# A change to a kernel

A Trainium2 kernel in raw Bass for eight cores. Each change is traced through the code before it is run; then its result is given, and at the end why.

## The inputs

From the reference program:

~~~python
kernel_name = 'mk_prb_d1_jaxref_2048_d8fb3e'
~~~

The reference program's inputs, by name, type and shape, before any split over the cores:

~~~text
L0_attn_q: float32 [4, 4096, 2048]
L0_attn_W_q: float32 [2048, 2048]
L0_attn_W_k: float32 [2048, 2048]
L0_attn_W_v: float32 [2048, 2048]
L0_attn_W_o: float32 [2048, 2048]
L0_ffn_w1: float32 [8192, 2048]
L0_ffn_b1: float32 [8192]
L0_ffn_ln_g: float32 [8192]
L0_ffn_ln_b: float32 [8192]
L0_ffn_w2: float32 [2048, 8192]
L0_ffn_b2: float32 [2048]
~~~

## The kernel

This version passes the check below. Parts that the changes do not touch are left out, as marked.

~~~python
import math
from contextlib import ExitStack
import numpy as np
import concourse.bass as bass
import concourse.mybir as mybir
from concourse.bass_utils import run_bass_kernel_spmd
F32 = mybir.dt.float32
BF16 = mybir.dt.bfloat16
FP8 = mybir.dt.float8e4
U8 = mybir.dt.uint8
AF = mybir.ActivationFunctionType
ALU = mybir.AluOpType
AX = mybir.AxisListType
MAGIC = 12582912.0
NEGBIG = -1.0e9
EPS = 1e-5
D = 2048
KV = 4096
OWN = 2048
INNER = 8192
DC = 16
NT = 32
NO = 16
SCALE = 1.0 / math.sqrt(D)
PE, DVE, ACT, POOL, SP = "pe", "dve", "act", "pool", "sp"
ENGS = (PE, DVE, ACT, POOL, SP)
class Prog:
    def __init__(self):
        self.nc = bass.Bass("TRN2", target_bir_lowering=False)
        self.q = {e: [] for e in ENGS}
        self.sems = {}
        self.cnt = {}
        self.passed = {e: {} for e in ENGS}
        self.phase = "0"
        self.dma_open = {}
        self.nbar = 0
    def sem(self, name):
        if name not in self.sems:
            self.sems[name] = self.nc.alloc_semaphore(name=name)
            self.cnt[name] = 0
        return self.sems[name]
    def bump(self, name, k):
        self.sem(name)
        self.cnt[name] += k
        return (name, self.cnt[name])
    def wait(self, eng, *toks):
        need = {}
        for t in toks:
            if t is not None and t[1] > need.get(t[0], 0):
                need[t[0]] = t[1]
        for name, v in need.items():
            if self.passed[eng].get(name, 0) < v:
                self.passed[eng][name] = v
                s = self.sem(name)
                self.q[eng].append(lambda e, s=s, v=v: e.wait_ge(s, v))
    def put(self, eng, fn, waits, sig=True):
        self.wait(eng, *waits)
        if not sig:
            self.q[eng].append(fn)
            return None
        tok = self.bump(f"{eng}_{self.phase}", 1)
        s = self.sems[tok[0]]
        self.q[eng].append(lambda e: fn(e).then_inc(s, 1))
        return tok
    def flush(self):
        todo = self.q
        self.q = {e: [] for e in ENGS}
        def run(items):
            def body(eng):
                for fn in items:
                    fn(eng)
            return body
# ... lines 73 to 77 left out
    def barrier(self, keep=()):
        for name, v in list(self.dma_open.items()):
            if name not in keep:
                self.wait(SP, (name, v))
                del self.dma_open[name]
        self.nbar += 1
        s, v = self.sem("bar"), 5 * self.nbar
        def stop(e):
            e.drain()
            e.nop().then_inc(s, 1)
            e.wait_ge(s, v)
        for eng in ENGS:
            self.q[eng].append(stop)
        self.flush()
    def dma(self, eng, slot, out, in_, *waits):
        self.wait(eng, *waits)
        tok = self.bump(slot, 16)
        self.dma_open[slot] = tok[1]
        s = self.sems[slot]
        self.q[eng].append(lambda e: e.dma_start(out=out, in_=in_).then_inc(s, 16))
        return tok
    def mm(self, out, lhsT, rhs, start, stop, *waits, sig=False):
        return self.put(PE, lambda e: e.matmul(out, lhsT, rhs, start=start, stop=stop), waits, sig)
    def tr(self, out, in_, ident, *waits, sig=False):
        return self.put(PE, lambda e: e.transpose(out, in_, ident), waits, sig)
    def act(self, out, in_, func, *waits, scale=1.0, bias=0.0, acc=None):
        return self.put(ACT, lambda e: e.activation(out, in_, func, bias=bias, scale=scale,
                                                    accum_out=acc), waits)
    def sgn8(self, out, in_, bias, *waits):
        return self.put(ACT, lambda e: e.activation(out, in_, AF.Sign, bias=bias, saturate=False),
                        waits)
    def acp(self, out, in_, *waits):
        return self.put(ACT, lambda e: e.copy(out, in_), waits)
    def vcp(self, out, in_, *waits):
        return self.put(DVE, lambda e: e.tensor_copy(out, in_), waits)
    def ts(self, out, in_, s1, s2, o1, o2, *waits):
        return self.put(DVE, lambda e: e.tensor_scalar(out, in_, s1, s2, o1, o2), waits)
    def ts1(self, out, in_, s1, o1, *waits):
        return self.put(DVE, lambda e: e.tensor_scalar(out, in_, s1, None, o1), waits)
    def tt(self, out, a, b, op, *waits):
        return self.put(DVE, lambda e: e.tensor_tensor(out, a, b, op), waits)
    def stt(self, out, a, s, b, o1, o2, *waits):
        return self.put(DVE, lambda e: e.scalar_tensor_tensor(out, a, s, b, o1, o2), waits)
    def red(self, out, in_, op, *waits, absv=False, neg=False):
        return self.put(DVE, lambda e: e.tensor_reduce(out, in_, axis=AX.X, op=op, negate=neg,
                                                       apply_absolute_value=absv), waits)
    def gtt(self, out, a, b, op, *waits):
        return self.put(POOL, lambda e: e.tensor_tensor(out, a, b, op), waits)
    def rcp(self, out, in_, *waits):
        return self.put(DVE, lambda e: e.reciprocal(out, in_), waits)
KB = 1024
R1, R2, R3, R4, BG, END = 0, 64 * KB, 136 * KB, 168 * KB, 186 * KB, 204 * KB
class Build(Prog):
    def declare(self):
        nc = self.nc
        def din(name, shape):
            return nc.dram_tensor(name, shape, F32, kind="ExternalInput").ap()
        def scr(name, shape, dt):
            return nc.dram_tensor(name, shape, dt, kind="Internal").ap()
# ... lines 137 to 146 left out
        self.b2_in = din("b2_in", [128, D])
# ... lines 148 to 150 left out
        self.y = nc.dram_tensor("y", [OWN, D], F32, kind="ExternalOutput").ap()
# ... lines 152 to 155 left out
        self.wq_scr = [scr("w1q_scr", [32, 128, 4096], FP8), scr("w2q_scr", [32, 128, 4096], FP8)]
        self.base_scr = scr("base_scr", [NO, 128, D], F32)
    def at(self, name, cols, dt, off):
        return self.nc.alloc_sbuf_tensor_at(name, [128, cols], dt, offset=self.org + off).ap()
    def banks(self, st, names, dts=None):
        out = []
        for n in names:
            dt = BF16 if n.startswith("T") else F32
            out.append(st.enter_context(self.nc.psum_tensor(n, [128, 1024 if dt == BF16 else 512],
                                                            dt)).ap())
        return out
    def init(self, st):
        nc = self.nc
        self.org = (nc.sbuf_base + 31) // 32 * 32
        off = [0]
        def const(name, cols, dt):
            size = cols * (2 if dt == BF16 else 4)
            t = self.at(name, cols, dt, off[0])
            off[0] += (size + 31) // 32 * 32
            return t
        self.ident = const("ident", 128, BF16)
        self.mask = const("mask", 256, F32)
        self.onesf = const("onesf", 128, F32)
# ... lines 179 to 185 left out
        self.RS = const("RS", 32, F32)
        self.NB = const("NB", 32, F32)
        self.QS = const("QS", 16, F32)
        self.BST = [const(f"BST{i}", 24, F32) for i in range(2)]
        self.DQ = const("DQ", 16, F32)
        self.D2 = const("D2", 16, F32)
        self.HS = [const(f"HS{i}", 32, F32) for i in range(2)]
        assert off[0] <= 3904
        self.org += 3904
        assert self.org + END <= nc.sbuf_usable_end
        self.WS = [self.at(f"WS{i}", 1024, F32, BG + 4 * KB * i) for i in range(4)]
        self.WS += [self.at(f"WS{4 + i}", 1024, F32, R4 + o * KB) for i, o in enumerate((8, 12, 4, 8))]
        self.O8 = [self.at(f"O8_{i}", 2048, FP8, o) for i, o in enumerate((BG + 16 * KB, R4 + 2 * KB))]
        identf = self.at("identf", 128, F32, R4)
        a = self.dma(SP, "i0", identf, self.ident_in)
        b = self.dma(SP, "i1", self.mask, self.mask_in)
        self.phase = "k"
        self.put(DVE, lambda e: e.memset(self.eps, EPS), ())
        self.put(DVE, lambda e: e.memset(self.nmag, -MAGIC), ())
        self.put(DVE, lambda e: e.memset(self.onesf, 1.0), ())
        self.c_tok = self.vcp(self.ident, identf, a, b)
        for eng in (ACT, PE, SP):
            self.wait(eng, self.c_tok)
    def tick(self, rate):
        self.due += rate
        while self.due >= 1.0:
            self.due -= 1.0
            if self.bg_n < self.bg_max:
                next(self.bg, None)
    def mean(self, wi):
        m = self.wm[wi]
        t = self.red(m[:, 3:4], self.absacc, ALU.add, self.stat_tok)
        t = self.mm(self.mean_ps[:, 0:1], self.onesf, m[:, 3:4], True, True, t, *self.mean_w, sig=True)
        t = self.ts(m[:, 0:1], self.mean_ps[:, 0:1], 1.0 / (D * INNER), 1e-5, ALU.mult, ALU.max, t)
        self.mean_rd = t
        self.mean_tok = self.rcp(m[:, 1:2], m[:, 0:1], t)
    def background(self):
        units = [(k, wi, u) for wi in range(2) for k in "sq" for u in range(128)]
        src = (self.w1_in, self.w2_in)
        ld, d, sto, in_buf = {}, {}, {}, {}
        self.loaded = 0
        ENG = {ACT: "a", POOL: "p", SP: "s"}
        self.wq_tok = [[[] for _ in range(32)] for _ in range(2)]
        self.bg_end = []
        def refill():
            while self.spare and self.loaded < len(units):
                n = self.loaded
                self.loaded += 1
                b, toks = self.spare.pop(0)
                _, wi, u = units[n]
                in_buf[n] = b
                ld[n] = self.dma(self.bg_eng, f"wl{ENG[self.bg_eng]}{b}", self.WS[b],
                                 src[wi][u // 2][:, (u % 2) * 1024:(u % 2 + 1) * 1024], *toks)
        def release(n, t):
            b = in_buf[n]
            if b in self.retire:
                self.retire.remove(b)
                self.retired[b] = t
            else:
                self.spare.append((b, (t,)))
            refill()
        def sign(n):
            _, wi, u = units[n]
            b = u // 2 % 2
            t = self.sgn8(self.O8[b][:, u % 2 * 1024:(u % 2 + 1) * 1024], self.WS[in_buf[n]], self.nmag,
                          d[n], sto.get(b), *self.o8_w)
            self.o8_w = ()
            release(n, t)
            if u % 2:
                sto[b] = self.dma(self.bg_eng, f"wst{ENG[self.bg_eng]}{b}",
                                  self.wq_scr[wi][u // 4][:, b * 2048:(b + 1) * 2048].bitcast(U8),
                                  self.O8[b].bitcast(U8), t)
                self.wq_tok[wi][u // 4].append(sto[b])
            self.bg_end = [t, *sto.values()]
        refill()
        yield
        for n, (kind, wi, u) in enumerate(units):
            if kind == "s":
                if u == 0 and n:
                    sign(n - 1)
                w = self.WS[in_buf[n]]
                t = self.act(w, w, AF.Abs, ld[n], acc=self.absacc[:, u:u + 1])
                release(n, t)
                self.stat_tok = t
            else:
                if u == 0:
                    self.mean(wi)
                w = self.WS[in_buf[n]]
                d[n] = self.ts(w, w, self.wm[wi][:, 1:2], MAGIC, ALU.mult, ALU.add, ld[n],
                               self.mean_tok)
                if u:
                    sign(n - 1)
            self.bg_n = n + 1
            yield
        sign(len(units) - 1)
    def phase_kq(self):
        st = ExitStack()
        W = [self.at(f"WKQ{j}", 4096, BF16, R2 + 8 * KB * j) for j in range(8)]
        T1 = [self.at("RT1a", 1024, F32, R2 + 64 * KB), self.at("RT1b", 1024, F32, R1 + 56 * KB)]
        T2 = [self.at("RT2a", 1024, F32, R2 + 68 * KB), self.at("RT2b", 1024, F32, R1 + 60 * KB)]
        XT = [self.at(f"XT{i}", 8192, BF16, R3 + 16 * KB * i) for i in range(2)]
        XA = [self.at(f"XA{i}", D, F32, R1 + 8 * KB * i) for i in range(4)]
        XN = [self.at(f"XN{i}", D, BF16, R1 + (32 + 4 * i) * KB) for i in range(3)]
        XQ = self.at("XQ", D, BF16, R1 + 44 * KB)
        XQT = [self.at(f"XQT{i}", D, BF16, R1 + (48 + 4 * i) * KB) for i in range(2)]
        TR = [self.at(f"TR{i}", 1024, F32, R4 + 4 * KB * i) for i in range(3)]
        KO = [self.at(f"KO{i}", 1024, BF16, R4 + (12 + 2 * i) * KB) for i in range(3)]
        self.QT = [self.at(f"QT{g}", 8192, BF16, R1 + 16 * KB * g) for g in range(4)]
        KP = [st.enter_context(self.nc.psum_tensor(f"KP{i}", [128, 1024], F32)).ap()
              for i in range(3)]
        TP = self.banks(st, ["TP0", "TP1"])
        MV, SD, RS, NB, QS = self.MV, self.SD, self.RS, self.NB, self.QS
# ... lines 298 to 302 left out
        pair_t, rope_mul, rope_t, ko_st, tr_ld, w_ld, xo_ld = {}, {}, {}, {}, {}, {}, {}
        own = lambda t: t % 2 == 0
        def load(t):
            if t < NT:
                xa_ld[t] = self.dma(SP, f"xa{t % 4}", XA[t % 4], self.x_in[t], xa_free.get(t - 4))
        def step_a(t):
            x = XA[t % 4]
            bst = self.BST[t % 2]
            for c in range(4):
                s = self.put(DVE, lambda e, c=c: e.bn_stats(bst[:, 6 * c:6 * c + 6],
                                                            x[:, 512 * c:512 * c + 512]),
                             (xa_ld[t],) if c == 0 else ())
            aggr[t] = self.put(DVE, lambda e: e.bn_aggr(MV[:, 2 * t:2 * t + 2], bst), (s,))
            rs_t[t] = self.act(SD[:, t:t + 1], MV[:, 2 * t + 1:2 * t + 2], AF.Sqrt, aggr[t],
                               bias=self.eps)
# ... lines 318 to 333 left out
        def step_c(t):
            i = t // 2
            x, q = XA[t % 4], QS[:, 8 * (i % 2):8 * (i % 2) + 8]
            a = self.red(q[:, 2:3], x, ALU.max, t32[t], absv=True)
            r = self.rcp(q[:, 3:4], SD[:, t:t + 1], r2_t[t])
            m = self.ts(self.amax[:, i:i + 1], q[:, 2:3], q[:, 3:4], 1e-5, ALU.mult, ALU.max, a, r)
            v = self.rcp(q[:, 4:5], self.amax[:, i:i + 1], m)
            s = self.ts(q[:, 5:6], q[:, 4:5], q[:, 3:4], 127.0, ALU.mult, ALU.mult, v)
            z = self.ts(x, x, q[:, 5:6], MAGIC, ALU.mult, ALU.add, s, xn_t[t])
            xq_t[t] = self.act(XQ, x, AF.Identity, z, xq_pe[0], bias=self.nmag)
            xa_free[t] = xq_t[t]
            load(t + 4)
        def transposes(src, dst, ready, *w):
            for h in range(2):
                for d in range(8):
                    pe = self.tr(TP[h][:, d * 128:(d + 1) * 128],
                                 src[:, (h * 8 + d) * 128:(h * 8 + d + 1) * 128], self.ident,
                                 ready, tp_free[h], sig=(d == 7))
                tp_free[h] = self.acp(dst[:, h * 1024:(h + 1) * 1024], TP[h], pe, *w)
            return pe, tp_free[1]
        def step_p(t):
            b = t // 4
            dst = XT[b % 2][:, (t % 4) * 2048:(t % 4 + 1) * 2048]
            xn_pe[t], xt_t[t] = transposes(XN[t % 3], dst, xn_t[t], pair_t.get(8 * (b - 2) + 7),
                                           xo_st.get(t - 8))
            if own(t):
                xo_st[t] = self.dma(SP, f"xos{t // 2 % 4}", self.xo_scr[t // 2], dst, xt_t[t])
        def step_q(t):
            i = t // 2
            xq_pe[0], ev = transposes(XQ, XQT[i % 2], xq_t[t], xqt_st.get(i - 2))
            xqt_st[i] = self.dma(SP, f"xqs{i % 2}", self.xq_scr[i], XQT[i % 2], ev)
        def trig(s):
            if s < 96:
                tr_ld[s] = self.dma(SP, f"tr{s % 3}", TR[s % 3], self.tr_in[s], rope_mul.get(s - 3))
        def xo_load(g):
            b = 8 + g
            for z in range(4):
                i = 4 * g + z
                t = 2 * i
                xo_ld[b, z] = self.dma(SP, f"xol{b % 2}{z}", XT[b % 2][:, z * 2048:(z + 1) * 2048],
                                       self.xo_scr[i], xo_st[t], pair_t[8 * (b - 2) + 7],
                                       *(xo_st[4 * (b - 2) + y] for y in (0, 2) if b < 10))
# ... lines 376 to 388 left out
        def rope(s):
# ... lines 390 to 407 left out
            else:
                qo = self.QT[b - 8][:, j * 1024:(j + 1) * 1024]
                gone = ()
                if s == 64:
                    gone = (rope_t[63], xn_pe[31], xq_pe[0], xn_t[31], xq_t[30], xn_st[29], xn_st[30],
                            xn_st[31], xqt_st[14], xqt_st[15])
                self.tt(qo[:, 0:512], t1[:, 0:512], t2[:, 512:1024], ALU.subtract, a, m, *gone)
                rope_t[s] = self.tt(qo[:, 512:1024], t2[:, 0:512], t1[:, 512:1024], ALU.add)
            trig(s + 3)
        for t in range(4):
            load(t)
        for j in range(8):
            w_ld[j, False] = self.dma(POOL, f"wkq{j}", W[j], self.wk_in[j],
                                      xa_ld[3] if j > 1 else None)
        for s in range(3):
            trig(s)
        plan = {}
        for t in range(NT):
            s0 = 2 * t - 11
            plan.setdefault(s0, []).append((step_a, t))
            plan.setdefault(s0 + 1, []).append((step_b, t))
            plan.setdefault(s0 + 2, []).append((step_p, t))
            if own(t):
                plan.setdefault(s0 + 2, []).append((step_c, t))
                plan.setdefault(s0 + 3, []).append((step_q, t))
        for s in range(min(plan), 96):
            if s >= 0:
                pair(s)
            for fn, t in plan.get(s, ()):
                fn(t)
            if s >= 0:
                if s >= 55 and s % 8 == 7 and s // 8 < 10:
                    xo_load(s // 8 - 6)
                rope(s)
            if s == 3:
                next(self.bg)
            elif s > 3:
                self.tick(1.1 if s < 64 else 2.0)
        while self.bg_n < 128:
            next(self.bg)
        self.pair_t, self.rope_t, self.ko_st, self.xn_st, self.xqt_st = pair_t, rope_t, ko_st, xn_st, xqt_st
        e = [rope_mul[93], rope_mul[94], rope_mul[95]]
        self.bank = [e[0], e[0], e[1], e[1], e[2], e[2], tp_free[0], tp_free[1]]
        self.o8_w = (e[0],)
        for b in (4, 5):
            self.spare.append((b, (e[2], ko_st[61], ko_st[62], ko_st[63])))
        st.close()
    def pieces(self):
        order = [("x", 0, q) for q in range(8)]
        order += [("x", e, q) for e in (1, 2, 3) for q in (6, 7, 5, 4, 3, 2, 1, 0)]
        order += [("v", v, 0) for v in range(16)]
        order += [("o", e, q) for e in range(4) for q in range(4)]
        self.order = order[::-1]
        self.U = [self.at(f"U{i}", 2048, BF16, R3 + 4 * KB * i) for i in range(8)]
        self.u_at, self.u_ld = {}, {}
        self.left = {}
    def fetch(self, slot, *waits):
        if not self.order:
            return
        kind, e, q = self.order[-1]
        if kind == "o" and slot > 5:
            self.left[slot] = waits
            return
        p = self.order.pop()
        dst = self.U[slot]
        if kind != "x":
            src = self.wv_in[e] if kind == "v" else self.wo_in[4 * e + q]
            tok = self.dma(POOL, f"uw{slot}", dst, src, *waits)
        else:
            src = self.xn_scr[4 * q:4 * q + 4, :, e * 512:(e + 1) * 512].rearrange("k p c -> p k c")
            dst = dst.rearrange("p (k c) -> p k c", k=4)
            tok = self.dma(SP, f"u{slot}", dst, src, *waits, *(self.xn_st[4 * q + z] for z in range(4)))
        self.u_at[p], self.u_ld[p] = slot, tok
    def phase_att(self):
        self.phase = "a"
        st = ExitStack()
        B = self.banks(st, [f"AT{i}" for i in range(8)])
        bank = self.bank
        QT = self.QT
        KBL = [self.at(f"KB{i}", 8192, BF16, R3 + 16 * KB * i) for i in range(2)]
        po = [0, 6 * KB, 20 * KB, 42 * KB]
        P = [self.at(f"P{g}", (8 * g + 6) * 512, BF16, R2 + po[g]) for g in range(4)]
        NBM, LB, CC = [self.at(n, 128, F32, R4 + 4 * KB + 512 * k)
                       for k, n in enumerate(("NBM", "LB", "CC"))]
        SS = self.at("SS", 64, F32, R4 + 4 * KB + 1536)
        DT = [self.at(f"DT{i}", 128, BF16, R4 + 6 * KB + 256 * i) for i in range(4)]
        self.AXT = self.at("AXT", 16 * 2048, BF16, R1)
        AXT = self.AXT
        s_bank, p_bank = (6, 7, 0, 1), (2, 3)
        kb_ld, kb_pe, exp_t, rc_t, dt_pe, pt_ev = {}, {}, {}, {}, {}, {}
        nS, ndt, nev = [0], [0], [0]
        todo, due = [], []
        self.mean_ps, self.mean_w, self.bg_max, self.bg_eng = B[2], [bank[2]], 512, POOL
        def kload(n):
            deps = [self.ko_st[8 * n + j] for j in range(8)]
            free = (self.pair_t[87], self.pair_t[95])[n] if n < 2 else kb_pe[n - 2]
            kb_ld[n] = self.dma(SP, f"kb{n % 2}", KBL[n % 2], self.kt_scr[n], free, *deps)
        def pdst(i, kb, n):
            g, il = i // 4, i % 4
            if kb <= 2 * g:
                v = P[g][:, kb * 2048:(kb + 1) * 2048].rearrange("p (k c) -> p k c", c=512)
                return v[:, 0:n, il * 128:(il + 1) * 128]
            b = (8 * g + 4) * 512
            v = P[g][:, b:b + 1024].rearrange("p (k c) -> p k c", c=256)
            return v[:, 0:n, (il - 2) * 128:(il - 1) * 128]
        def unit(kb, i):
            g, il = i // 4, i % 4
            w = min(512, 128 * (2 * i + 2) - 512 * kb)
            z = s_bank[nS[0] % 4]
            nS[0] += 1
            S = B[z]
            for d in range(DC):
                c = (d // 2) * 1024 + (d % 2) * 512
                t = self.mm(S[:, 0:w], QT[g][:, c + il * 128:c + il * 128 + 128],
                            KBL[kb % 2][:, c:c + w], d == 0, d == DC - 1,
                            self.rope_t[71 + 8 * g], kb_ld[kb], bank[z], sig=(d == DC - 1))
            kb_pe[kb] = t
            col = i * 8 + kb
            if kb == i // 2:
                off = 256 * i - 512 * kb
                t = self.tt(S[:, off:off + 256], S[:, off:off + 256], self.mask, ALU.add, t)
            t = self.red(NBM[:, col:col + 1], S[:, 0:w], ALU.max, t, neg=True)
            bank[z] = exp_t[i] = self.act(pdst(i, kb, w // 128),
                                          S[:, 0:w].rearrange("p (k c) -> p k c", c=128), AF.Exp, t,
                                          bias=NBM[:, col:col + 1], acc=LB[:, col:col + 1])
        def final(i):
            k, c0, ss = i // 2 + 1, i * 8, SS[:, 4 * i:4 * i + 4]
            a = self.red(ss[:, 0:1], NBM[:, c0:c0 + k], ALU.min, exp_t[i])
            b = self.act(CC[:, c0:c0 + k], NBM[:, c0:c0 + k], AF.Exp, a, scale=-1.0, bias=ss[:, 0:1])
            c = self.tt(LB[:, c0:c0 + k], LB[:, c0:c0 + k], CC[:, c0:c0 + k], ALU.mult, b)
            c = self.red(ss[:, 1:2], LB[:, c0:c0 + k], ALU.add, c)
            c = self.rcp(ss[:, 2:3], ss[:, 1:2], c)
            rc_t[i] = self.ts1(CC[:, c0:c0 + k], CC[:, c0:c0 + k], ss[:, 2:3], ALU.mult, c)
        def ptrans(i):
            for kb in range(i // 2 + 1):
                n = min(4, 2 * i + 2 - 4 * kb)
                m = ndt[0]
                ndt[0] += 1
                dt, z, col = DT[m % 4], p_bank[m % 2], i * 8 + kb
                t = self.ts1(dt, self.ident, CC[:, col:col + 1], ALU.mult, rc_t[i], dt_pe.get(m - 4))
                v = pdst(i, kb, n)
                for k in range(n):
                    dt_pe[m] = self.mm(B[z][:, k * 128:(k + 1) * 128], v[:, k, :], dt, True, True, t,
                                       exp_t[i], bank[z], sig=(k == n - 1))
                src = B[z][:, 0:n * 128].rearrange("p (k c) -> p k c", c=128)
                bank[z] = (self.acp if m % 2 else self.vcp)(v, src, dt_pe[m])
                pt_ev[i, m % 2] = bank[z]
                yield
        def sprinkle(n):
            while n and todo:
                if next(todo[0], todo) is todo:
                    todo.pop(0)
                else:
                    n -= 1
        kload(0)
        kload(1)
        for kb in range(8):
            for i in range(2 * kb, 16):
                unit(kb, i)
                if i < 2 * kb + 2:
                    final(i)
                    due.append((nS[0] + 2, ptrans(i)))
                while due and due[0][0] <= nS[0]:
                    todo.append(due.pop(0)[1])
                sprinkle(1 if kb < 3 else 2 if kb < 6 else 4)
                self.tick(1.45)
                if kb == 0 and i == 0:
                    bank[2] = self.mean_rd
            if kb < 6:
                kload(kb + 2)
        for z in range(8):
            self.fetch(z, kb_pe[6 + z // 4])
        def attx(e, g, idx):
            set_ = ((4, 5, 6, 7), (0, 1, 2, 3))[idx % 2]
            ready = [t for i in range(4 * g, 4 * g + 4) for t in (pt_ev.get((i, 0)), pt_ev.get((i, 1)))]
            kbs = [2 * g, 2 * g + 1] + list(range(2 * g - 1, -1, -1))
            for y, kb in enumerate(kbs):
                p = ("x", e, kb)
                U = self.U[self.u_at[p]]
                for k in range(4):
                    kc = 4 * kb + k
                    off = 128 * max(0, (kc - 8 * g) // 2)
                    if kb <= 2 * g:
                        mov = P[g][:, kc * 512 + off:(kc + 1) * 512]
                    else:
                        c = (8 * g + 4) * 512 + k * 256
                        mov = P[g][:, c + off - 256:c + 256]
                    for d in range(4):
                        stop = y == len(kbs) - 1 and k == 3
                        t = self.mm(B[set_[d]][:, off:512],
                                    U[:, k * 512 + d * 128:k * 512 + (d + 1) * 128], mov,
                                    y == 0 and k == 0, stop, self.u_ld[p], bank[set_[d]], *ready,
                                    sig=(stop or (k == 3 and d == 3)))
                        if stop:
                            dst = AXT[:, (e * 4 + d) * 2048 + g * 512:(e * 4 + d) * 2048 + (g + 1) * 512]
                            bank[set_[d]] = (self.acp if d % 2 else self.vcp)(dst, B[set_[d]], t)
                            self.ax_ev[d % 2] = bank[set_[d]]
                    sprinkle(2)
                if (g == 3 if e == 0 else kb >= 2 * g):
                    self.fetch(self.u_at[p], t)
                self.tick(1.5)
# ... lines 609 to 617 left out
    def phase_ffn(self):
# ... lines 619 to 623 left out
        AXT = self.AXT
        AVT = self.at("AVT", 16 * 2048, BF16, R2)
        H = [self.at(f"H{i}", INNER, F32, R1 + 32 * KB * i) for i in range(2)]
        Q2T = [self.at(f"Q2T{i}", 64 * 256, BF16, R2 + 32 * KB * i) for i in range(2)]
        QB = [self.at(f"QB{i}", 2048, BF16, R2 + (64 + 4 * i) * KB) for i in range(2)]
        JK = self.at("JK", 1024, BF16, R4)
        DQ, D2, HS = self.DQ, self.D2, self.HS
        XQ = [self.at(f"XQF{i}", D, BF16, R4 + (4 + 4 * i) * KB) for i in range(2)]
        B1 = [self.at(f"B1_{i}", 512, F32, R4 + (12 + 2 * i) * KB) for i in range(2)]
        BA = [self.at(f"BA{i}", 512, F32, R4 + 16 * KB + 2 * KB * i) for i in range(2)]
        B2 = self.at("B2", 512, F32, R4 + 16 * KB)
        XR = [self.at(f"XR{i}", 512, F32, o) for i, o in
              enumerate((R2 + 64 * KB, R4 + 12 * KB, R4 + 14 * KB))]
        BS = [self.at(f"BS{i}", 512, F32, R2 + (66 + 2 * i) * KB) for i in range(3)]
        W1A = [self.at(f"W1A{i}", 4096, FP8, o) for i, o in
               enumerate((R2 + 64 * KB, R2 + 68 * KB, R3 + 24 * KB, R3 + 28 * KB))]
        W1B = [self.at(f"W1B{i}", 4096, FP8, BG + 2 * KB + 4 * KB * i) for i in range(4)]
        W2 = [self.at(f"W2_{i}", 4096, FP8, R3 + 4 * KB * i) for i in range(4)]
        GB = [self.at(f"GB{i}", 1024, F32, R3 + (16 + 4 * i) * KB) for i in range(4)]
        NW2 = 4
        f1_free = {0: self.bank[2], 1: self.bank[3]}
        tp_free = [self.bank[0], self.bank[1]]
        yp_free = {z: self.bank[4 + z] for z in range(4)}
        ax_ev = list(self.ax_ev)
        self.mean_ps, self.mean_w = F1[0], [f1_free[0]]
        ny = [0]
        av_pe, av_ev = {}, {}
        w1_ld, w1_pe = {}, {}
        def w1load(k, *w):
            if k < 256:
                buf = (W1A if k < 32 else W1B)[k % 4]
                w1_ld[k] = self.dma(SP, f"w1{k % 4}", buf, self.wq_scr[0][k % 32],
                                    w1_pe.get(k - 4) if k % 32 or k > 32 else None,
                                    *self.wq_tok[0][k % 32], *w)
        self.bg_eng = SP
        for v in range(16):
            p = ("v", v, 0)
            U = self.U[self.u_at[p]]
            if v == 13:
                self.retire = {4, 5}
            for g in range(4):
                n = ny[0] % 4
                ny[0] += 1
                for d in range(DC):
                    t = self.mm(YP[n], U[:, d * 128:(d + 1) * 128],
                                AXT[:, d * 2048 + g * 512:d * 2048 + (g + 1) * 512], d == 0,
                                d == DC - 1, self.u_ld[p], *ax_ev, yp_free[n], sig=(d == DC - 1))
                yp_free[n] = av_ev[g] = self.acp(AVT[:, v * 2048 + g * 512:v * 2048 + (g + 1) * 512],
                                                 YP[n], t)
                self.tick(1.45)
            av_pe[v] = t
            self.fetch(self.u_at[p], t)
        f1_free[0] = self.mean_rd
        w1load(0, av_pe[0])
        w1load(1, av_pe[0])
        w1load(2, *self.left[6])
        w1load(3, *self.left[7])
        dq_t = self.ts(DQ, self.amax, self.wm[0][:, 0:1], 1.0 / 127.0, ALU.mult, ALU.mult)
        b1_ld, b1_free, xq_ld, xq_pe = {}, {}, {}, {}
        w2_ld, w2_pe, ba_ld, y_t, y_st = {}, {}, {}, {}, {}
        h_free, hsq = {}, {}
        gb_ld, gb_free, qb_pe = {}, {}, {}
        q2_pe, q2_ev, d2_t, b_st = {}, {}, {}, {}
        nf, nq, nyo = [0], [0], [0]
        jk = [None]
        yorder = [(2 * g + z, e) for g in range(8) for e in range(4) for z in range(2)]
        def xload(i, *w):
            if i < NO:
                xq_ld[i] = self.dma(SP, f"xqf{i % 2}", XQ[i % 2], self.xq_scr[i], xq_pe.get(i - 2),
                                    self.xqt_st[i], *w)
        def w2load(k, *w):
            if k < 256:
                w2_ld[k] = self.dma(SP, f"w2{k % NW2}", W2[k % NW2], self.wq_scr[1][k % 32],
                                    w2_pe.get(k - NW2), *self.wq_tok[1][k % 32], *w)
        def b1load(n, *w):
            if n < 128:
                c = n % 16
                b1_ld[n] = self.dma(POOL, f"b1{n % 2}", B1[n % 2], self.b1_in[:, c * 512:(c + 1) * 512],
                                    b1_free.get(n - 2), *w)
        gbuf = lambda n: 2 + n % 2 if n < 16 else n % 4
        def gbload(n, *w):
            if n < 128:
                c = (n % 16) // 2
                src = (self.g_in, self.be_in)[n % 2][:, c * 1024:(c + 1) * 1024]
                gb_ld[n] = self.dma(POOL, f"gb{gbuf(n)}", GB[gbuf(n)], src, gb_free.get(gbuf(n)), *w)
        def baload(n, *w):
            if n < 64:
                i, e = yorder[n]
                ba_ld[n] = self.dma(POOL, f"ba{n % 2}", BA[n % 2],
                                    self.base_scr[i][:, e * 512:(e + 1) * 512], y_st.get(n - 2),
                                    b_st[i, e], *w)
        def ffn1(g, fill):
            grp = (2 * g, 2 * g + 1)
            for c in range(16):
                n = 16 * g + c
                bk = {i: (2 * n + i) % 2 for i in grp}
                for z in range(2):
                    k = 2 * n + z
                    wbuf = (W1A if k < 32 else W1B)[k % 4]
                    for i in grp:
                        m = bk[i]
                        for d in range(8):
                            dd = 8 * z + d
                            t = self.mm(F1[m], XQ[i % 2][:, dd * 128:(dd + 1) * 128],
                                        wbuf[:, d * 512:(d + 1) * 512], dd == 0, dd == 15,
                                        w1_ld[k], xq_ld[i], f1_free[m], sig=(d == 7))
# ... lines 730 to 755 left out
        def pass2(g):
# ... lines 757 to 808 left out
            def quant(u):
                i, q = units[u]
                hq = H[i % 2][:, q * 2048:(q + 1) * 2048]
                n = nq[0] + u
                a = self.ts(hq, hq, HS[i % 2][:, 27:28], MAGIC, ALU.mult, ALU.add, s_t[i])
                qt[u] = self.ts1(QB[n % 2], hq, MAGIC, ALU.subtract, a, qb_pe.get(n - 2), *self.qb_w)
                self.qb_w = ()
                h_free[i % 2, q] = qt[u]
# ... lines 817 to 819 left out
            for u in range(8):
# ... lines 821 to 823 left out
                for z in range(2):
# ... lines 825 to 829 left out
                    tp_free[z] = self.acp(q2[:, o:o + 8, i % 2, :],
                                          TP[z].rearrange("p (o q) -> p o q", q=128), t,
                                          q2_pe.get(g - 2))
                    q2_ev[g] = tp_free[z]
                    qb_pe[n] = t
                if u < 6:
                    quant(u + 2)
                yield
                if g < 7:
                    yield
            nq[0] += 8
        def ffn2(g, fill):
            at = None
            for e in range(4):
                for rz in range(8):
                    k = 32 * g + 8 * e + rz
                    for t in range(2):
# ... lines 847 to 849 left out
                        for o in range(8):
                            oc = 8 * rz + o
                            pe = self.mm(YP[bk], Q2T[g % 2][:, oc * 256 + t * 128:oc * 256 + t * 128 + 128],
                                         W2[k % NW2][:, o * 512:(o + 1) * 512], oc == 0, oc == 63,
                                         w2_ld[k], q2_ev[g], yp_free[bk], sig=(o == 7))
                        w2_pe[k] = pe
                        if rz == 7:
                            y_t[n] = self.stt(BA[n % 2], YP[bk], D2[:, i:i + 1], BA[n % 2], ALU.mult,
                                              ALU.add, pe, ba_ld[n], d2_t[i])
                            yp_free[bk] = y_t[n]
                            y_st[n] = self.dma(POOL, f"yo{n % 2}",
                                               self.y[i * 128:(i + 1) * 128, e * 512:(e + 1) * 512],
                                               BA[n % 2], y_t[n])
                            baload(n + 2)
                    w2load(k + NW2)
                    if at != "ready" or (g == 6 and 8 * e + rz > 26):
                        at = next(fill, None)
                        if g == 6 and at is None:
                            at = "ready" if 8 * e + rz > 18 else None
            q2_pe[g] = pe
        assert not self.retire
        gone = [self.retired[4], self.retired[5]]
        xload(0, *gone)
        xload(1, *gone)
        b1load(0, *gone)
        b1load(1, *gone)
        def ticks(rate):
            while True:
                self.tick(rate)
                yield
        self.qb_w = ()
        ffn1(0, ticks(0.75))
        f1_end = w1_pe[31]
        xr_ld, xr_free = {}, {}
        cells = [(e, i) for e in range(4) for i in range(NO)]
        def xrload(n, *w):
            if n < 64:
                e, i = cells[n]
                xr_ld[n] = self.dma(SP, f"xr{n % 3}", XR[n % 3],
                                    self.x_in[2 * i][:, e * 512:(e + 1) * 512], xr_free.get(n - 3), *w)
        for n in range(3):
            xrload(n, f1_end, b1_free[15])
        gbload(0, f1_end)
        gbload(1, f1_end)
        self.bg_eng = ACT
        for b in (6, 7):
            self.spare.append((b, (f1_end, *gone)))
        fill = pass2(0)
        normed = False
        b2_ld = self.dma(SP, "b2", B2, self.b2_in[:, 0:512])
        for n, (e, i) in enumerate(cells):
            bk = ny[0] % 4
            ny[0] += 1
            for v in range(16):
                p = ("o", e, v // 4)
                t = self.mm(YP[bk], AVT[:, v * 2048 + i * 128:v * 2048 + i * 128 + 128],
                            self.U[self.u_at[p]][:, (v % 4) * 512:(v % 4 + 1) * 512], v == 0, v == 15,
                            self.u_ld[p], av_ev[i // 4], yp_free[bk], sig=(v == 15 or i == 15))
                if i == 15 and v % 4 == 3:
                    self.fetch(self.u_at[p], t)
            yp_free[bk] = self.tt(BS[n % 3], YP[bk], XR[n % 3], ALU.add, t, xr_ld[n],
                                  b_st.get(cells[n - 3][::-1] if n > 2 else None), f1_end)
            xr_free[n] = yp_free[bk]
            a = self.tt(BS[n % 3], BS[n % 3], B2, ALU.add, yp_free[bk], b2_ld)
            b_st[i, e] = self.dma(SP, f"bs{n % 3}", self.base_scr[i][:, e * 512:(e + 1) * 512],
                                  BS[n % 3], a)
            xrload(n + 3)
            if i == 15 and e < 3:
                b2_ld = self.dma(SP, "b2", B2, self.b2_in[:, (e + 1) * 512:(e + 2) * 512], a)
            if n > 3 and n % 2 == 0 and not normed:
                normed = next(fill) == "normed"
            if n == 48:
                self.retire = {6, 7}
            if n < 58:
                self.tick(0.8)
        assert normed
        o_end = [t, a, b_st[13, 3], b_st[14, 3], b_st[15, 3]]
        for _ in self.bg:
            pass
        assert not self.retire
        for i in (2, 3):
            xload(i, self.retired[6], self.retired[7])
        for k in range(32, 36):
            w1load(k, *self.bg_end)
        for n in (16, 17):
            b1load(n, *o_end)
# ... lines 936 to 939 left out
        for n in range(2):
            baload(n, *o_end, *self.bg_end)
        self.qb_w = (b_st[13, 3], b_st[14, 3], b_st[15, 3])
        next(fill)
        ffn1(1, fill)
        for _ in fill:
# ... lines 946 to 948 left out
            ffn2(g, fill)
            if g < 6:
                ffn1(g + 2, fill)
            for _ in fill:
                pass
        self.barrier()
        st.close()
    def build(self):
        self.declare()
        self.due, self.bg_n, self.bg_max = 0.0, 0, 128
        self.bg_eng, self.spare = ACT, [(b, ()) for b in range(4)]
        self.retire, self.retired = set(), {}
        st = ExitStack()
        with st:
            with self.nc.Block() as block:
                self.block = block
                self.init(st)
                self.bg = self.background()
                self.phase_kq()
                self.pieces()
                self.phase_att()
                self.phase_ffn()
        return self.nc
def lay_out(inputs):
    x = np.asarray(inputs["L0_attn_q"], dtype=np.float32)
    f = lambda n: np.asarray(inputs[n], dtype=np.float32)
    perm = np.concatenate([np.arange(0, D, 2), np.arange(1, D, 2)])
    def pairs(w):
        w = w[:, perm].reshape(16, 128, 2, 8, 128)
        return np.ascontiguousarray(w.transpose(3, 1, 0, 2, 4).reshape(8, 128, 4096))
# ... lines 979 to 986 left out
    w2 = np.ascontiguousarray(w2.reshape(64, 128, 2048))
    rep = lambda v: np.ascontiguousarray(np.broadcast_to(v[None, :], (128, v.shape[0])))
    b1, g, be, b2 = (rep(f(n)) for n in ("L0_ffn_b1", "L0_ffn_ln_g", "L0_ffn_ln_b", "L0_ffn_b2"))
    inv = 1.0 / (10000.0 ** (np.arange(0, D, 2, dtype=np.float64) / D))
    ang = np.outer(np.arange(KV, dtype=np.float64), inv)
    cos, sin = np.cos(ang).T, np.sin(ang).T
    ident = np.eye(128, dtype=np.float32)
    tri = np.tril(np.ones((128, 128), np.float32))
    causal = np.where(tri > 0, 0.0, np.float32(NEGBIG)).astype(np.float32)
    def trig(rows, scale):
        n = len(rows) // 512
        c = (cos[:, rows] * scale).astype(np.float32).reshape(8, 128, n, 512)
        s = (sin[:, rows] * scale).astype(np.float32).reshape(8, 128, n, 512)
        t = np.concatenate([c, s], axis=3).transpose(2, 0, 1, 3)
        return np.ascontiguousarray(t.reshape(8 * n, 128, 1024))
# ... lines 1002 to 1011 left out
    for core in range(2 * x.shape[0]):
# ... lines 1013 to 1020 left out
def kernel(**inputs):
    maps, owners = lay_out(inputs)
    nc = Build().build()
    res = run_bass_kernel_spmd(nc, maps, core_ids=list(range(len(maps))))
    x = inputs["L0_attn_q"]
    out = np.empty((x.shape[0], KV, D), dtype=np.float32)
    for core, r in enumerate(res.results):
        bi, own = owners[core]
        out[bi][own] = r["y"]
    return out
~~~

## The check

Each version is built for the chip and then run in the instruction-level simulator with its race detector on. The run must end, and the outputs must be finite and agree with the reference within bounds. A version can fail by a data race, a semaphore race, a deadlock, NaN or inf, wrong values, a read of memory that it has not written, or a refusal by the build. The simulator fills memory that was never written with NaN and refuses most reads of bytes that still belong to an earlier tile.

## Change 1, to the kernel above

~~~diff
--- before.py
+++ after.py
@@ -195,7 +195,8 @@
         assert self.org + END <= nc.sbuf_usable_end
         self.WS = [self.at(f"WS{i}", 1024, F32, BG + 4 * KB * i) for i in range(4)]
         self.WS += [self.at(f"WS{4 + i}", 1024, F32, R4 + o * KB) for i, o in enumerate((8, 12, 4, 8))]
-        self.O8 = [self.at(f"O8_{i}", 2048, FP8, o) for i, o in enumerate((BG + 16 * KB, R4 + 2 * KB))]
+        self.O8 = [self.at(f"O8_{i}", 2048, FP8, o) for i, o in
+                   enumerate((BG + 16 * KB, R4 + 2 * KB, R4, R4 + 16 * KB))]
         identf = self.at("identf", 128, F32, R4)
         a = self.dma(SP, "i0", identf, self.ident_in)
         b = self.dma(SP, "i1", self.mask, self.mask_in)
@@ -219,10 +220,16 @@
         t = self.ts(m[:, 0:1], self.mean_ps[:, 0:1], 1.0 / (D * INNER), 1e-5, ALU.mult, ALU.max, t)
         self.mean_rd = t
         self.mean_tok = self.rcp(m[:, 1:2], m[:, 0:1], t)
+    def o8_retire(self):
+        for b, toks in [f for f in self.o8_free if f[0] in self.o8_gone]:
+            self.o8_free.remove((b, toks))
+            self.o8_gone.remove(b)
+            self.o8_end[b] = toks
     def background(self):
         units = [(k, wi, u) for wi in range(2) for k in "sq" for u in range(128)]
         src = (self.w1_in, self.w2_in)
-        ld, d, sto, in_buf = {}, {}, {}, {}
+        ld, d, in_buf = {}, {}, {}
+        ob = [0]
         self.loaded = 0
         ENG = {ACT: "a", POOL: "p", SP: "s"}
         self.wq_tok = [[[] for _ in range(32)] for _ in range(2)]
@@ -246,17 +253,21 @@
             refill()
         def sign(n):
             _, wi, u = units[n]
-            b = u // 2 % 2
+            toks = ()
+            if u % 2 == 0:
+                ob[0], toks = self.o8_free.pop(0)
+            b, h = ob[0], u // 2 % 2
             t = self.sgn8(self.O8[b][:, u % 2 * 1024:(u % 2 + 1) * 1024], self.WS[in_buf[n]], self.nmag,
-                          d[n], sto.get(b), *self.o8_w)
-            self.o8_w = ()
+                          d[n], *toks)
             release(n, t)
             if u % 2:
-                sto[b] = self.dma(self.bg_eng, f"wst{ENG[self.bg_eng]}{b}",
-                                  self.wq_scr[wi][u // 4][:, b * 2048:(b + 1) * 2048].bitcast(U8),
-                                  self.O8[b].bitcast(U8), t)
-                self.wq_tok[wi][u // 4].append(sto[b])
-            self.bg_end = [t, *sto.values()]
+                s = self.dma(self.bg_eng, f"wst{ENG[self.bg_eng]}{b}",
+                             self.wq_scr[wi][u // 4][:, h * 2048:(h + 1) * 2048].bitcast(U8),
+                             self.O8[b].bitcast(U8), t)
+                self.wq_tok[wi][u // 4].append(s)
+                self.o8_free.append((b, (s,)))
+                self.o8_retire()
+            self.bg_end = [t, *(t for _, k in self.o8_free for t in k)]
         refill()
         yield
         for n, (kind, wi, u) in enumerate(units):
@@ -448,7 +459,8 @@
         self.pair_t, self.rope_t, self.ko_st, self.xn_st, self.xqt_st = pair_t, rope_t, ko_st, xn_st, xqt_st
         e = [rope_mul[93], rope_mul[94], rope_mul[95]]
         self.bank = [e[0], e[0], e[1], e[1], e[2], e[2], tp_free[0], tp_free[1]]
-        self.o8_w = (e[0],)
+        tail = (*e, ko_st[61], ko_st[62], ko_st[63])
+        self.o8_free = [(0, ()), (1, tail), (2, tail), (3, tail)]
         for b in (4, 5):
             self.spare.append((b, (e[2], ko_st[61], ko_st[62], ko_st[63])))
         st.close()
@@ -490,11 +502,11 @@
         NBM, LB, CC = [self.at(n, 128, F32, R4 + 4 * KB + 512 * k)
                        for k, n in enumerate(("NBM", "LB", "CC"))]
         SS = self.at("SS", 64, F32, R4 + 4 * KB + 1536)
-        DT = [self.at(f"DT{i}", 128, BF16, R4 + 6 * KB + 256 * i) for i in range(4)]
+        DT = [self.at(f"DT{i}", 128, BF16, R4 + 6 * KB + 256 * i) for i in range(8)]
         self.AXT = self.at("AXT", 16 * 2048, BF16, R1)
         AXT = self.AXT
-        s_bank, p_bank = (6, 7, 0, 1), (2, 3)
-        kb_ld, kb_pe, exp_t, rc_t, dt_pe, pt_ev = {}, {}, {}, {}, {}, {}
+        s_bank, p_bank = (6, 7, 0, 1, 4, 5), (2, 3)
+        kb_ld, kb_pe, exp_t, rc_t, dt_t, dt_pe, pt_ev = {}, {}, {}, {}, {}, {}, {}
         nS, ndt, nev = [0], [0], [0]
         todo, due = [], []
         self.mean_ps, self.mean_w, self.bg_max, self.bg_eng = B[2], [bank[2]], 512, POOL
@@ -513,7 +525,7 @@
         def unit(kb, i):
             g, il = i // 4, i % 4
             w = min(512, 128 * (2 * i + 2) - 512 * kb)
-            z = s_bank[nS[0] % 4]
+            z = s_bank[nS[0] % 6]
             nS[0] += 1
             S = B[z]
             for d in range(DC):
@@ -538,20 +550,31 @@
             c = self.red(ss[:, 1:2], LB[:, c0:c0 + k], ALU.add, c)
             c = self.rcp(ss[:, 2:3], ss[:, 1:2], c)
             rc_t[i] = self.ts1(CC[:, c0:c0 + k], CC[:, c0:c0 + k], ss[:, 2:3], ALU.mult, c)
+        def diag(i, kb):
+            m, col = ndt[0], i * 8 + kb
+            ndt[0] += 1
+            dt_t[i, kb] = m, self.ts1(DT[m % 8], self.ident, CC[:, col:col + 1], ALU.mult, rc_t[i],
+                                      dt_pe.get(m - 8))
         def ptrans(i):
-            for kb in range(i // 2 + 1):
+            blocks = range(i // 2 + 1)
+            for kb in blocks[:2]:
+                diag(i, kb)
+            yield
+            for kb in blocks:
                 n = min(4, 2 * i + 2 - 4 * kb)
-                m = ndt[0]
-                ndt[0] += 1
-                dt, z, col = DT[m % 4], p_bank[m % 2], i * 8 + kb
-                t = self.ts1(dt, self.ident, CC[:, col:col + 1], ALU.mult, rc_t[i], dt_pe.get(m - 4))
+                m, t = dt_t[i, kb]
+                y = nev[0] % 2
+                nev[0] += 1
+                dt, z = DT[m % 8], p_bank[y]
                 v = pdst(i, kb, n)
                 for k in range(n):
                     dt_pe[m] = self.mm(B[z][:, k * 128:(k + 1) * 128], v[:, k, :], dt, True, True, t,
                                        exp_t[i], bank[z], sig=(k == n - 1))
                 src = B[z][:, 0:n * 128].rearrange("p (k c) -> p k c", c=128)
-                bank[z] = (self.acp if m % 2 else self.vcp)(v, src, dt_pe[m])
-                pt_ev[i, m % 2] = bank[z]
+                bank[z] = (self.acp if y else self.vcp)(v, src, dt_pe[m])
+                pt_ev[i, y] = bank[z]
+                if kb + 2 < len(blocks):
+                    diag(i, kb + 2)
                 yield
         def sprinkle(n):
             while n and todo:
@@ -566,7 +589,8 @@
                 unit(kb, i)
                 if i < 2 * kb + 2:
                     final(i)
-                    due.append((nS[0] + 2, ptrans(i)))
+                    due.append((nS[0] + 3, ptrans(i)))
+                    next(due[-1][1])
                 while due and due[0][0] <= nS[0]:
                     todo.append(due.pop(0)[1])
                 sprinkle(1 if kb < 3 else 2 if kb < 6 else 4)
@@ -660,7 +684,8 @@
             p = ("v", v, 0)
             U = self.U[self.u_at[p]]
             if v == 13:
-                self.retire = {4, 5}
+                self.retire, self.o8_gone = {4, 5}, {2, 3}
+                self.o8_retire()
             for g in range(4):
                 n = ny[0] % 4
                 ny[0] += 1
@@ -685,7 +710,8 @@
         gb_ld, gb_free, qb_pe = {}, {}, {}
         q2_pe, q2_ev, d2_t, b_st = {}, {}, {}, {}
         nf, nq, nyo = [0], [0], [0]
-        jk = [None]
+        assert not self.o8_gone
+        jk = [self.o8_end[2][0]]
         yorder = [(2 * g + z, e) for g in range(8) for e in range(4) for z in range(2)]
         def xload(i, *w):
             if i < NO:
@@ -868,7 +894,7 @@
                             at = "ready" if 8 * e + rz > 18 else None
             q2_pe[g] = pe
         assert not self.retire
-        gone = [self.retired[4], self.retired[5]]
+        gone = [self.retired[4], self.retired[5], *self.o8_end[2], *self.o8_end[3]]
         xload(0, *gone)
         xload(1, *gone)
         b1load(0, *gone)
@@ -896,7 +922,7 @@
             self.spare.append((b, (f1_end, *gone)))
         fill = pass2(0)
         normed = False
-        b2_ld = self.dma(SP, "b2", B2, self.b2_in[:, 0:512])
+        b2_ld = self.dma(SP, "b2", B2, self.b2_in[:, 0:512], *gone)
         for n, (e, i) in enumerate(cells):
             bk = ny[0] % 4
             ny[0] += 1
@@ -958,6 +984,7 @@
         self.due, self.bg_n, self.bg_max = 0.0, 0, 128
         self.bg_eng, self.spare = ACT, [(b, ()) for b in range(4)]
         self.retire, self.retired = set(), {}
+        self.o8_gone, self.o8_end = set(), {}
         st = ExitStack()
         with st:
             with self.nc.Block() as block:
~~~

### Trace

1. The diff, hunk by hunk.
   - `O8` grows to four 2 KiB tiles, adding R4+0 and R4+16K.
   - `o8_retire` is added, and `sign` takes buffers from `self.o8_free`. The `wst*` semaphores now run over b = 0..3.
   - The end of `phase_kq` seeds `o8_free` with `tail` tokens.
   - `DT` grows from 4 to 8 tiles, at R4+6K..8K. `s_bank` gains banks 4 and 5, taken `% 6`.
   - `diag` is split out of `ptrans`, with `DT[m % 8]` and `dt_pe.get(m - 8)`. Two diagonals are written before the first yield.
   - Deadlines become `nS + 3`, with an immediate `next`.
   - `phase_ffn` retires buffers 2 and 3 at v == 13. `jk`, `gone` and `b2_ld` take their tokens.
   - `build` initialises `o8_gone` and `o8_end`.

2. O8 space. `TR` covers R4+0..12K and `KO` covers R4+12K..18K. O8_1 and O8_2 lie on TR0, and O8_3 lies on KO[2]. `tail` holds `rope_mul[93..95]` and `ko_st[61..63]`, which are the last users of all three slots of each set. O8_0 at BG+16K..18K meets no printed `phase_kq` tile. In attention the statistics fill R4+4K..5.75K, `DT` ends at 8K, WS4 starts at 8K and WS5 ends at 16K. There is no overlap.

3. O8 rotation. Can `pop(0)` find an empty list, or can two stores share a semaphore in flight? At most one buffer is held between an even and an odd u, so two remain free with four buffers and at least one with two. A buffer returns as `(b, (s,))`, and the next even `sgn8` waits for s before its store bumps `wst..b` again. The full multiple of 16 is awaited, so each value has one meaning. The two stores of a `u // 4` go to halves h = 0 and 1, and both tokens are in `wq_tok`.

4. Retirement. At v == 13 the free ones leave at once, and a held one leaves at its odd u. Twelve ticks of 1.45 cover that, so `assert not self.o8_gone` holds. B2 lies on O8_3 and waits `*gone`. JK lies on O8_2, and `jk` starts from `o8_end[2][0]`; the lines of `ffn1` that use it are left out.

5. PSUM. Banks 4 and 5 belonged to KP2, and `self.bank[4]`, `self.bank[5]` are `rope_mul[95]`. Each later use waits `bank[z]`, the exp token, and `attx` waits it again. Bank 2 still takes `mean_rd` at kb 0, i 0. The first `ptrans` matmul comes at nS 4, after that. The early `next` issues only DVE writes of DT and touches no bank.

6. DT numbering. `diag` takes m in the order of allocation, while matmuls run in the order of i. Is `dt_pe[m-8]` always set when `diag` asks for it? `dict.get` gives None otherwise, and `wait` skips None.
   - First trips: i = 0 takes m0, i = 1 takes m1. They are consumed at nS 4 and 5. i = 2,3 take m2..m5, consumed by nS 23.
   - Middle: i = 4,5 take m6,7 and m8,9, then m10 and m11. i = 6,7 use 12..19, and i = 8,9 use 20..29, the last consumed at nS 60. Every m-8 is consumed by then.

7. kb 5, nS 61..66, `sprinkle(2)`. i = 10 takes m30,31 and i = 11 takes m32,33. `ptrans(10)` becomes due at 64 and allocates 34..37. It runs its six blocks at 64, 65 and 66. `ptrans(11)` has run none.

8. kb 6, nS 67..70, `sprinkle(4)`.
   - nS 67: `final(12)`, m38,39. Four blocks of i = 11 run and allocate 40..43. m40 asks for `dt_pe[32]`, set by the block just issued; m41 asks for 33, likewise.
   - nS 68: `final(13)`, m44,45. The last two blocks of i = 11 run.
   - nS 70: `ptrans(12)` is due. Blocks 0..3 use m38,39,46,47 and allocate 46..49. m46 and m47 ask for 38 and 39, both set.

9. kb 7, nS 71. `final(14)` takes m50,51. `ptrans(13)` is due at 68 + 3 = 71. `sprinkle(4)` then does:
   - (12,4): matmuls on m48, then `diag(12,6)` takes m52 and asks for `dt_pe[44]`. m44 is (13,0), whose matmuls have not been issued, so the answer is None. DT[4] is overwritten.
   - (12,5) on m49, then (12,6) on m52.
   - (13,0): its matmuls read DT[4], which now holds the scale of (12,6). Then `diag(13,2)` takes m53 and asks for `dt_pe[45]`. That is (13,1), also not issued: None. DT[5] is written again.

10. Are these accesses ordered? For DT[4], mm(12,6) waits m52's token before mm(13,0) follows on PE, so that case is ordered but reads the wrong diagonal. For DT[5], mm(13,1) is issued at nS 72. Its waits are `t` = m45's token, `exp_t[13]`, and `bank[z]`, which is the evacuation of (12,6). All of these were issued before m53. The matmuls of `unit(7, 15)` in between wait for bank 5's old exp token, from nS 66. Nothing on PE waits for m53 or a later DVE instruction before mm(13,1). In the other direction, m53's write waits `rc_t[13]` and at most what DVE had already waited for, and no token of (13,1) exists yet. So the DVE write of DT[5] and PE's read of it have no order. The Trainium skill's overview says engines run in parallel and synchronise only through semaphores.

11. Is it closed elsewhere? `ptrans` reads `dt_t[i, kb]` for m and t, and t is the old token. No line renews it. The eight slots do cover the count outstanding (six at most), but the slot at m-8 need not be a free one, because i = 13's pair waits while i = 12 goes on allocating. After nS 72 the same happens to the pair of i = 15, under the allocations of i = 13 and 14.

12. Weighing. The O8 pool, the banks and the retirement close as far as the printed lines show. The DT ring does not: m53 overwrites DT[5] while mm(13,1) still has to read it, with no wait on either side. The build order is fixed, so this missing edge exists on every run. It should be reported as a race in attention, before the outputs, spoilt by the wrong diagonal in (13,0), can be compared. The forecast is a data race on DT, with wrong values as the runner-up.

Verdict before the run: it fails with a data race (chance of passing: 4 in 100).

### Result

The version failed with a data race.

~~~text
RaceCondition: Single-core race (core 0)
READ(DT5_134) without proper synchronization with prior op WRITE(DT5_134) which is DVE instruction #940, but this READ is only synchronized with DVE instructions through #939.
Prior Instruction I-21298 : DVE TensorScalarPtr out=[dt.bfloat16@DT5_134_set:[[128, 128], [1, 128]]] in=[dt.bfloat16@ident_44_set:[[128, 128], [1, 128]], dt.float32@CC_127_set+106:[[128, 128], [1, 1]]] op0=AluOpType.mult reverse0=False op1=AluOpType.bypass reverse1=False apply_transpose=False is_tensor_scalar_addr=False is_scalar_tensor_tensor=False is_tensor_tensor_scan=False negate_second_output=False  update:S[dve_a]++1
Current Instruction I-5638 :  PE Matmult out=[dt.float32@AT2_set:[[512, 128], [1, 128]]] in=[dt.bfloat16@DT5_134_set:[[128, 128], [1, 128]], dt.bfloat16@P3_124_set+2176:[[15360, 128], [1, 128]]] start_tensor_calc=True stop_tensor_calc=True tile_size=(128, 128) tile_position=(0, 0) 
~~~

## Trying a fix

Steps 9 and 10 found it: DVE #940 is m53, (13,2), as CC+106 = 13*8+2; the PE read into AT2 is mm(13,1), as P3+2176 = 2048+128, synchronized through #939. Slots must return on consumption. Deadline +3 also leaves 18 blocks, two beyond attx's likely first 16.

~~~diff
--- before.py
+++ after.py
@@ -508,5 +508,5 @@
         s_bank, p_bank = (6, 7, 0, 1, 4, 5), (2, 3)
         kb_ld, kb_pe, exp_t, rc_t, dt_t, dt_pe, pt_ev = {}, {}, {}, {}, {}, {}, {}
-        nS, ndt, nev = [0], [0], [0]
+        nS, nev, dt_free = [0], [0], list(range(8))
         todo, due = [], []
         self.mean_ps, self.mean_w, self.bg_max, self.bg_eng = B[2], [bank[2]], 512, POOL
@@ -552,8 +552,7 @@
             rc_t[i] = self.ts1(CC[:, c0:c0 + k], CC[:, c0:c0 + k], ss[:, 2:3], ALU.mult, c)
         def diag(i, kb):
-            m, col = ndt[0], i * 8 + kb
-            ndt[0] += 1
-            dt_t[i, kb] = m, self.ts1(DT[m % 8], self.ident, CC[:, col:col + 1], ALU.mult, rc_t[i],
-                                      dt_pe.get(m - 8))
+            m, col = dt_free.pop(0), i * 8 + kb
+            dt_t[i, kb] = m, self.ts1(DT[m], self.ident, CC[:, col:col + 1], ALU.mult, rc_t[i],
+                                      dt_pe.get(m))
         def ptrans(i):
             blocks = range(i // 2 + 1)
@@ -566,9 +565,10 @@
                 y = nev[0] % 2
                 nev[0] += 1
-                dt, z = DT[m % 8], p_bank[y]
+                dt, z = DT[m], p_bank[y]
                 v = pdst(i, kb, n)
                 for k in range(n):
                     dt_pe[m] = self.mm(B[z][:, k * 128:(k + 1) * 128], v[:, k, :], dt, True, True, t,
                                        exp_t[i], bank[z], sig=(k == n - 1))
+                dt_free.append(m)
                 src = B[z][:, 0:n * 128].rearrange("p (k c) -> p k c", c=128)
                 bank[z] = (self.acp if y else self.vcp)(v, src, dt_pe[m])
@@ -603,4 +603,6 @@
             self.fetch(z, kb_pe[6 + z // 4])
         def attx(e, g, idx):
+            if idx:
+                sprinkle(64)
             set_ = ((4, 5, 6, 7), (0, 1, 2, 3))[idx % 2]
             ready = [t for i in range(4 * g, 4 * g + 4) for t in (pt_ev.get((i, 0)), pt_ev.get((i, 1)))]
~~~

A slot returns only after its matmuls are issued, and the next diagonal waits for their dt_pe token. At most three generators hold two slots each, so six of eight are live and pop(0) finds one. Draining before idx 1 is meant to keep late blocks off banks 2 and 3 while attx accumulates there. Left-out lines that move due into todo and use jk are the remaining risk; a pass is likely. Chance of passing: 86 in 100.

The patched version passed the check.

The run confirms that the race is gone and that eight slots suffice; the patched version was not run on a chip. Returning slots by `dt_free.append(m)` cures the fault and gives up no part of the change. The drain `if idx: sprinkle(64)` is unproven: it guesses at left-out lines, no message showed a fault there, and no run tested it alone. It may add order, giving up overlap of late blocks with `attx`.

## Why change 1 failed

The deciding rule, that engines order only through semaphores, comes from the Trainium skill's overview. In the base kernel `ts1` and its matmuls stood in the same trip, so the matmuls of m-4 had always been issued when their token was looked up. A chip would be harmed: besides the race, (13,0) reads the diagonal of (12,6) in every order (not run).

The trace in hindsight. The forecast was right, by the right cause. Step 9 decided it, with step 10 for the missing order.

Step 11 is false in "the same happens to the pair of i = 15, under the allocations of i = 13 and 14". Recounted: m58 and m59 of i = 13 overwrite the pair of i = 14 (m50, m51). The pair of i = 15 (m54, m55) is hit by m62 and m63 of i = 14 alone. Step 3 miscounts in "two remain free with four buffers": with at most one of four buffers held, three remain free. Its conclusion that `pop(0)` never finds an empty list stands.

The wrong diagonal in (13,0), named as runner-up, has the same cause, and the patched version does not have it. This failure says nothing about the closings on O8, banks and retirement; the patched version keeps that code. The use of `jk` rested on left-out lines.

To carry over. When a ring's allocation is moved ahead of its use and several generators interleave, run the numbers until allocation order and consumption order part, and check that the token looked up by `m - 8` already exists rather than coming back as None.
